# A change to a kernel

A Trainium2 kernel in raw Bass. Each change is traced through the code before it is run; then its result is given, and at the end why.

## The inputs

From the reference program:

~~~python
kernel_name = 'mk_xattn_ffn_d1_seqx_r8_f5f931'
~~~

The reference program's inputs, by name, type and shape:

~~~text
x: float32 [4, 512, 128]
ctx_1024: float32 [4, 77, 128]
L0_xattn_w_q: float32 [128, 128]
L0_xattn_b_q: float32 [128]
L0_xattn_w_kv: float32 [128, 256]
L0_xattn_b_kv: float32 [256]
L0_xattn_w_out: float32 [128, 128]
L0_xattn_b_out: float32 [128]
L0_ffn_gate_w: float32 [8, 128]
L0_ffn_gate_b: float32 [8]
L0_ffn_w1: float32 [8, 128, 176]
L0_ffn_b1: float32 [8, 176]
L0_ffn_w3: float32 [8, 128, 176]
L0_ffn_b3: float32 [8, 176]
L0_ffn_w2: float32 [8, 176, 128]
L0_ffn_b2: float32 [8, 128]
L0_ffn_sw1: float32 [128, 176]
L0_ffn_sb1: float32 [176]
L0_ffn_sw3: float32 [128, 176]
L0_ffn_sb3: float32 [176]
L0_ffn_sw2: float32 [176, 128]
L0_ffn_sb2: float32 [128]
~~~

## The kernel

This version passes the check below. Parts that the changes do not touch are left out, as marked.

~~~python
from contextlib import ExitStack
import concourse.bass as bass
from concourse import mybir
from concourse.alu_op_type import AluOpType as ALU
B, S, D, Z = 4, 512, 128, 77
HEADS, HD = 16, 8
E, HID = 8, 176
P = 128
NT = S // P
HZ = HEADS * Z
NZC = -(-HZ // P)
HZP = NZC * P
HALF = HZ // 2
QUART = HZ // 4
VC = HD + 1
VW_W = HEADS * VC
WIN_HEADS = 11
NFC = -(-(E + 1) * HID // P)
NEC = E * HID // P
FP = NFC * P
BANK = 512
# ... lines 22 to 37 stand in the diff
    st = ExitStack()
    with st:
        def sb(name, cols, dt=f32):
            return st.enter_context(nc.sbuf_tensor(name, [P, cols], dt))
        def bank(name, n=1):
            return st.enter_context(nc.psum_tensor(name, [P, n * BANK], f32))
        def sem(name):
            return st.enter_context(nc.semaphore(name))
# ... lines 46 to 59 stand in the diff
        w3_hi, w3_lo = sb("w3_hi", FP, f32r), sb("w3_lo", FP, f32r)
        w2_hi, w2_lo = sb("w2_hi", FP, f32r), sb("w2_lo", FP, f32r)
        b2_st = sb("b2_st", D, f32r)
        sel = sb("sel", NEC * P, f32r)
# ... lines 64 to 71 stand in the diff
        mhalf = sb("mhalf", B * NT)
        spare = sb("spare", 1)
        xn1, xn2 = sb("xn1", S), sb("xn2", S)
        xt = sb("xt", S)
        q_hi, q_lo = sb("q_hi", S, f32r), sb("q_lo", S, f32r)
# ... lines 77 to 84 left out
        x2t_hi, x2t_lo = sb("x2t_hi", S, f32r), sb("x2t_lo", S, f32r)
        gmax, gsum, grec = sb("gmax", NT), sb("gsum", NT), sb("grec", NT)
        ge, gs, gbias = sb("ge", NT * E), sb("gs", NT * E), sb("gbias", NT * E)
        cgt, ceq = sb("cgt", NT * E * E), sb("ceq", NT * E * E)
        rank, chosen = sb("rank", NT * E), sb("chosen", NT * E)
# ... lines 90 to 100 stand in the diff
        y_sb = sb("y_sb", S)
        ps_lg = bank("ps_lg", 2)
        ps_t = bank("ps_t")
        ps_m = bank("ps_m")
        ps_u, ps_v = bank("ps_u"), bank("ps_v")
        ps_rby = bank("ps_rby", 2)
        ps_rb = ps_rby[:, 0:BANK]
# ... lines 108 to 114 stand in the diff
        def turn_bank(f, g):
            return ps_t if f is not None else (ps_t, ps_u, ps_v)[g]
        def lg_banks(f, half):
            return ps_rby if f is None and half % 2 else ps_lg
        def group(g):
            return range(4 * g, min(4 * g + 4, NZC))
        def routed(n):
            return CHUNKS[n] < NEC
# ... lines 123 to 129 stand in the diff
            return sum(1 for i in chunks if i < n)
        x0_in, x_in = sem("x0_in"), sem("x_in")
        kv_in = sem("kv_in")
        attn_in, wo_in = sem("attn_in"), sem("wo_in")
        ffn_in = sem("ffn_in")
        out_done = sem("out_done")
        pads = sem("pads")
        k_proj, k_bias, k_split = sem("k_proj"), sem("k_bias"), sem("k_split")
        ones_ready, xb_ready = sem("ones_ready"), sem("xb_ready")
        w2_half, w_his, w_split = sem("w2_half"), sem("w_his"), sem("w_split")
        ln1_stats, ln1_mv, ln1_eps, ln1_rstd = (sem(n) for n in ("ln1_stats", "ln1_mv", "ln1_eps", "ln1_rstd"))
# ... lines 141 to 148 stand in the diff
        mx_ready, lg_sub = sem("mx_ready"), sem("lg_sub")
        pt_ps_ready, pt_moved = sem("pt_ps_ready"), sem("pt_moved")
        av_ready, rden_ready, ao_ready = sem("av_ready"), sem("rden_ready"), sem("ao_ready")
        aot_ps_ready, aot_ready, proj_ready, x1_ready = (sem(n) for n in ("aot_ps_ready", "aot_ready", "proj_ready", "x1_ready"))
        x2_ps_ready, x2_ready, x2_hi_ready, x2_lo_ready = (sem(n) for n in ("x2_ps_ready", "x2_ready", "x2_hi_ready", "x2_lo_ready"))
        gate_ready, gchain, gexp_ready, gsub_ready = sem("gate_ready"), sem("gchain"), sem("gexp_ready"), sem("gsub_ready")
        rw_ready, rwt_ps_ready, rwt_ready = (sem(n) for n in ("rw_ready", "rwt_ps_ready", "rwt_ready"))
        u_ready, u_moved = sem("u_ready"), sem("u_moved")
        v_ready, p_ready = sem("v_ready"), sem("p_ready")
        t_ready, rb_ready, pr_ready, h_ready = sem("t_ready"), sem("rb_ready"), sem("pr_ready"), sem("h_ready")
        h_hi_ready = sem("h_hi_ready")
# ... lines 160 to 166 stand in the diff
                both(a, a - 1)
            last(B - 1)
        def spread_keys(engine, kb, k, a):
            return engine.tensor_tensor(kb[:, :].rearrange("p (h z) -> p h z", h=HEADS),
                                        k[:, bass.ds(a * Z, Z)].bitcast(f32).unsqueeze(1).broadcast_to([P, HEADS, Z]),
# ... lines 172 to 174 left out
        def _(sp):
            sp.dma_start(x_all[:, 0:S], x[0, :, :]).then_inc(x0_in, 16)
            sp.dma_start(wkv_sb[:, :], w_kv).then_inc(kv_in, 16)
            sp.dma_start(ctx_sb[:, :], ctx_t).then_inc(kv_in, 16)
# ... lines 179 to 185 stand in the diff
            sp.dma_start(w1_sb[:, 0:(E + 1) * HID], w1).then_inc(ffn_in, 16)
            sp.dma_start(w3_sb[:, 0:(E + 1) * HID], w3).then_inc(ffn_in, 16)
            sp.dma_start(w2_sb[:, 0:FP - D], w2[:, 0:FP - D]).then_inc(ffn_in, 16)
            last = (E + 1) * HID - (NFC - 1) * P
            sp.wait_ge(pads, 5)
            sp.dma_start(w2_sb[0:last, FP - D:FP], w2[0:last, FP - D:FP]).then_inc(ffn_in, 16)
            sp.dma_start(gw_sb[:, 0:E], gate_wt).then_inc(ffn_in, 16)
            for q in range(3):
# ... lines 194 to 202 stand in the diff
            def store(b):
                sp.wait_ge(y_moved, b + 2)
                sp.dma_start(out[b, :, :], y_sb[:, :]).then_inc(out_done, 16)
            fetch(1)
            with sp.Fori(2, B) as b:
# ... lines 208 to 211 left out
            sp.wait_ge(out_done, 16 * (B + 1))
        @block.gpsimd
        def _(pool):
# ... lines 215 to 225 left out
                rstd_step(rstd2[:, :], veps2[:, :]).then_inc(ln2_rstd, 1)
            def keys(a):
# ... lines 228 to 241 stand in the diff
                pool.wait_ge(ln1_rstd, 2)
                pool.tensor_tensor(b2_st[third, :], b2_sb[third, :], b2_st[third, :].bitcast(f32), ALU.subtract).then_inc(w_split, 1)
                pool.wait_ge(w_split, 1)
                for i, (lo, w, hi) in enumerate(((w1_lo, w1_sb, w1_hi), (w3_lo, w3_sb, w3_hi), (w2_lo, w2_sb, w2_hi))):
                    pool.wait_ge(w_his, 2 + i)
                    pool.tensor_tensor(lo[:, :], w[:, :], hi[:, :].bitcast(f32), ALU.subtract).then_inc(w_split, 1)
            def multiply(f, n):
                pool.wait_ge(p_ready, f * NFC + n + 3)
                pool.wait_ge(rb_moved, f * len(AIDED) + before(AIDED, n) + 2)
                pool.wait_ge(h_ready, f * NFC + n - 1)
                pool.tensor_tensor(pr_sb[n % 2][:, :], rb_sb[:, :], p_sb[n % 2][:, :], ALU.mult).then_inc(pr_aided, 1)
            def lower(f, n):
                k = f * NFC + n
                pool.wait_ge(h_hi_ready, f * len(SPLIT) + before(SPLIT, n) + 1)
                pool.wait_ge(down_done, k + 1)
                pool.tensor_tensor(h_lo[n % 3][:, :], h_sb[h_slot(n)][:, :], h_hi[n % 3][:, :].bitcast(f32),
                                   ALU.subtract).then_inc(h_lo_ready, 1)
            def first():
                pool.wait_ge(ln1_eps, 1)
                rstd_step(rstd1[:, 0:NT], veps1[:, 0:NT]).then_inc(ln1_rstd, 1)
# ... lines 262 to 270 stand in the diff
                                   x_all[:, :].rearrange("p (t d) -> p t d", d=D),
                                   vec[:, V_BO:V_BO + D].unsqueeze(1).broadcast_to([P, B * NT, D]),
                                   ALU.add).then_inc(xb_ready, 1)
                pool.wait_ge(ln1_eps, 2)
                rstd_step(rstd1[:, NT:B * NT], veps1[:, NT:B * NT]).then_inc(ln1_rstd, 1)
                weights()
# ... lines 277 to 286 stand in the diff
                rstd2_step(a)
                multiply(f, 10)
# ... lines 289 to 298 stand in the diff
            for s, credit in ((pt_moved, 1), (u_moved, 1), (y_moved, 1), (out_done, 16)):
                act.sem_inc(s, credit)
            act.wait_ge(k_proj, 1)
            act.activation(k_f[:, :], ps_t[:, 0:B * Z], ACT.Identity, bias=bk).then_inc(k_bias, 1)
            def weights(i):
                if i == 0:
                    act.wait_ge(ffn_in, 16 * N_FFN_IN)
                    act.wait_ge(pads, N_PADS)
                    act.activation(w2_sb[:, NEC * P:FP], w2_sb[:, NEC * P:FP], ACT.Copy, scale=0.5).then_inc(w2_half, 1)
                    act.activation(b2_st[:, :], b2_sb[:, :], ACT.Copy).then_inc(w_his, 1)
# ... lines 309 to 311 left out
                act.activation(hi[:, :], w[:, :], ACT.Copy).then_inc(w_his, 1)
            def normalise_2(a, tiles):
                act.wait_ge(ln2_shift, a)
                for t in tiles:
                    act.activation(tile_of(xn2, t), tile_of(x1, t), ACT.Identity,
                                   bias=nmr2[:, t:t + 1], scale=rstd2[:, t:t + 1]).then_inc(xn2_ready, 1)
            def move_xt(a):
                act.wait_ge(xt_ps_ready, a + 1)
                act.activation(xt[:, :], ps_t[:, :], ACT.Copy).then_inc(xt_ready, 1)
# ... lines 321 to 331 stand in the diff
                act.wait_ge(lg_sub, a * 2 * NT + half + 2)
                act.activation(part, part, ACT.Exp).then_inc(exp_done, 1)
            def move_pt(a, t, g, f):
                cols = min(BANK, HZP - g * BANK)
# ... lines 336 to 338 left out
                act.activation(pt[t % 2][:, g * BANK:g * BANK + cols], turn_bank(f, g)[:, 0:cols], ACT.Copy).then_inc(pt_moved, 1)
            def move_aot(a):
                act.wait_ge(aot_ps_ready, a + 1)
                act.activation(aot[:, :], ps_t[:, :], ACT.Identity, bias=bv).then_inc(aot_ready, 1)
            def move_x2(a):
                act.wait_ge(x2_ps_ready, a + 1)
                act.activation(x2t[:, :], ps_t[:, :], ACT.Copy).then_inc(x2_ready, 1)
            def x2_upper(f):
                act.wait_ge(x2_ps_ready, f + 1)
                act.wait_ge(v_ready, f * NFC + 1)
                act.activation(x2t_hi[:, :], ps_t[:, :], ACT.Copy).then_inc(x2_hi_ready, 1)
# ... lines 350 to 352 left out
            def move_rwt(f):
                act.wait_ge(rwt_ps_ready, f + 1)
                act.activation(rwt[:, :], ps_t[:, :], ACT.Copy).then_inc(rwt_ready, 1)
            def u_step(f, n):
                k, c = f * NFC + n, CHUNKS[n]
                act.wait_ge(u_ready, k + 1)
                act.wait_ge(p_ready, k + 1)
                act.activation(u_sb[n % 2][:, :], ps_u[:, :], ACT.Identity, bias=vec[:, V_B1 + c:V_B1 + c + 1]) \
                    .then_inc(u_moved, 1)
            def move_rb(f, n):
                if n not in AIDED:
                    return
                e = f * NEC + n - NSH
                act.wait_ge(rb_ready, e + 1)
                act.wait_ge(pr_aided, f * len(AIDED) + before(AIDED, n) + 1)
                act.activation(rb_sb[:, :], ps_rb[:, :], ACT.Copy).then_inc(rb_moved, 1)
            def tanh_step(f, n):
                act.wait_ge(p_ready, f * NFC + n + 3)
                act.activation(t_sb[n % 2][:, :], p_sb[n % 2][:, :], ACT.Tanh, scale=0.5).then_inc(t_ready, 1)
            def upper(f, n):
                if n not in SPLIT:
                    return
                k = f * NFC + n
                act.wait_ge(h_ready, k + 1)
                act.wait_ge(down_done, k + 1)
                act.activation(h_hi[n % 3][:, :], h_sb[h_slot(n)][:, :], ACT.Copy).then_inc(h_hi_ready, 1)
            def move_y(f):
                act.wait_ge(down_done, f * NFC + NFC + 3)
# ... lines 381 to 392 stand in the diff
                for t in range(NT):
                    for g in range(3):
# ... lines 395 to 404 left out
                tanh_step(0, 0)
            def both(a, f):
# ... lines 407 to 424 stand in the diff
                    move_pt(a, t, 0, f)
                    move_pt(a, t, 1, f)
                    upper(f, n - 1)
# ... lines 428 to 450 left out
                tanh_step(a, 0)
                move_y(f)
# ... lines 453 to 470 stand in the diff
                    dve.bn_stats(stats1[:, 6 * t:6 * t + 6], tile_of(x_all, t)).then_inc(ln1_stats, 1)
            def ln1(tiles):
# ... lines 473 to 479 left out
            def normalise1(part, tiles):
# ... lines 481 to 483 left out
                for t in tiles:
                    dve.tensor_scalar(tile_of(xn1 if part == 0 else x_all, t), tile_of(x_all, t), mv1[:, 2 * t:2 * t + 1],
                                      rstd1[:, t:t + 1], ALU.subtract, ALU.mult).then_inc(ln1_done, 1)
            def q_lower(a):
                dve.wait_ge(q_hi_ready, a + 1)
                dve.scalar_tensor_tensor(q_lo[:, :], ps_m[:, :], bq, q_hi[:, :].bitcast(f32),
                                         ALU.add, ALU.subtract).then_inc(q_lo_ready, 1)
            def logits(a, half, f):
                t, g = divmod(half, 2)
                k = a * 2 * NT + half
                dst = lg[t % 2][:, g * HALF:(g + 1) * HALF].rearrange("p (a h z) -> p a h z", a=2, z=Z)
                m = mx[:, g * 8:g * 8 + 8].rearrange("p (a h) -> p a h", a=2)
                src = lg_banks(f, half)[:, :].rearrange("p (a n) -> p a n", a=2)[:, :, 0:QUART].rearrange("p a (h z) -> p a h z", z=Z)
# ... lines 497 to 499 left out
                if t == 0:
                    dve.tensor_tensor(dst, src, cst[:, C_TRI:C_TRI + Z].unsqueeze(1).unsqueeze(1).broadcast_to([P, 2, 4, Z]),
                                      ALU.subtract).then_inc(lg_masked, 1)
                    src = dst
                    dve.wait_ge(lg_masked, 2 * a + g + 1)
                dve.tensor_reduce(m, src, AX, ALU.max).then_inc(mx_ready, 1)
                dve.wait_ge(mx_ready, k + 2)
                dve.tensor_tensor(dst, src, m.unsqueeze(3).broadcast_to([P, 2, 4, Z]), ALU.subtract).then_inc(lg_sub, 1)
            def normalise(a, pr):
                src = ps_m[:, 0:2 * VW_W].rearrange("p (t h v) -> p t h v", t=2, v=VC)
                rd = rden[:, :].rearrange("p (t h) -> p t h", t=2)
                dve.wait_ge(av_ready, a * NT + 2 * pr + 2)
                dve.reciprocal(rd, src[:, :, :, HD]).then_inc(rden_ready, 1)
                dve.wait_ge(rden_ready, 2 * a + pr + 1)
                dve.tensor_tensor(ao[:, 2 * pr * P:2 * (pr + 1) * P].rearrange("p (t h v) -> p t h v", t=2, v=HD),
                                  src[:, :, :, 0:HD], rd.unsqueeze(3).broadcast_to([P, 2, HEADS, HD]),
                                  ALU.mult).then_inc(ao_ready, 1)
            def residual(a):
                dve.wait_ge(proj_ready, a + 1)
                dve.wait_ge(xb_ready, 1)
                dve.tensor_tensor(x1[:, :], ps_m[:, :], xb_all[:, bass.ds(a * S, S)], ALU.add).then_inc(x1_ready, 1)
            def stats2_step(a):
                dve.wait_ge(x1_ready, a + 1)
                for t in range(NT):
                    dve.bn_stats(stats2[:, 6 * t:6 * t + 6], tile_of(x1, t)).then_inc(ln2_stats, 1)
# ... lines 525 to 557 left out
            def router_softmax(f):
                dve.wait_ge(gexp_ready, f + 1)
                link(f, 2, dve.tensor_reduce(gsum[:, :], tok(ge), AX, ALU.add))
                link(f, 3, dve.reciprocal(grec[:, :], gsum[:, :]))
                link(f, 4, dve.tensor_tensor(tok(gs), tok(ge), per_token(grec), ALU.mult))
                link(f, 5, dve.tensor_tensor(tok(gbias), tok(gs),
                                             vec[:, V_GB:V_GB + E].unsqueeze(1).broadcast_to([P, NT, E]), ALU.add))
            def router_compare(f):
                mine = tok(gbias).unsqueeze(3).broadcast_to([P, NT, E, E])
                others = tok(gbias).unsqueeze(2).broadcast_to([P, NT, E, E])
                dve.tensor_tensor(cgt[:, :].rearrange("p (t e f) -> p t e f", e=E, f=E), others, mine, ALU.is_gt)
                last = dve.tensor_tensor(ceq[:, :].rearrange("p (t e f) -> p t e f", e=E, f=E), others, mine, ALU.is_equal)
                last.then_inc(gchain, 1)
            def router_choose(f):
                dve.wait_ge(gchain, f * LINKS + 6)
                eqt = ceq[:, :].rearrange("p (t n) -> p t n", t=NT)
                link(f, 7, dve.tensor_tensor(eqt, eqt, cst[:, C_LT:C_LT + E * E].unsqueeze(1).broadcast_to([P, NT, E * E]), ALU.mult))
                link(f, 8, dve.tensor_tensor(cgt[:, :], cgt[:, :], ceq[:, :], ALU.add))
                link(f, 9, dve.tensor_reduce(rank[:, :], cgt[:, :].rearrange("p (n f) -> p n f", f=E), AX, ALU.add))
                link(f, 10, dve.tensor_scalar(chosen[:, :], rank[:, :], 2.0, None, ALU.is_lt))
                link(f, 11, dve.tensor_tensor(tok(gs), tok(gs), tok(chosen), ALU.mult))
                link(f, 12, dve.tensor_copy(rw_hi[:, :], gs[:, :]))
                hi = tok(rw_hi).bitcast(f32)
                dve.tensor_copy(rw3[:, :, 0:E], hi)
                dve.tensor_copy(rw3[:, :, 64:64 + E], hi)
                dve.tensor_tensor(rw3[:, :, 32:32 + E], tok(gs), hi, ALU.subtract).then_inc(rw_ready, 1)
            def p_step(f, n):
# ... lines 585 to 591 left out
                dve.scalar_tensor_tensor(p_sb[n % 2][:, :], ps_v[:, :], vec[:, V_B3 + c:V_B3 + c + 1],
                                         u_sb[n % 2][:, :], ALU.add, ALU.mult).then_inc(p_ready, 1)
            def multiply(f, n):
                if n in ALONE:
                    k, e = f * NFC + n, f * NEC + n - NSH
                    dve.wait_ge(h_ready, k - 1)
                    dve.wait_ge(p_ready, k + 3)
                    dve.wait_ge(rb_ready, e + 1)
                    dve.tensor_tensor(pr_sb[n % 2][:, :], ps_rb[:, :], p_sb[n % 2][:, :], ALU.mult).then_inc(pr_ready, 1)
            def gate(f, n):
                k, src = f * NFC + n, p_sb[n % 2]
                if n in ALONE:
                    dve.wait_ge(pr_ready, f * len(ALONE) + before(ALONE, n) + 2)
                if n in AIDED:
                    dve.wait_ge(pr_aided, f * len(AIDED) + before(AIDED, n) + 2)
                if routed(n):
                    src = pr_sb[n % 2]
                dve.wait_ge(t_ready, k + 1)
                dve.wait_ge(down_done, k + 1)
# ... lines 611 to 616 stand in the diff
                normalise1(0, range(0, NT))
# ... lines 618 to 620 left out
                dve.tensor_tensor(k_lo[:, :], k_f[:, :], k_hi[:, :].bitcast(f32), ALU.subtract).then_inc(k_split, 1)
# ... lines 622 to 633 stand in the diff
                        logits(0, 2 * t + 4, None)
# ... lines 635 to 653 left out
            def both(a, f):
# ... lines 655 to 694 left out
                multiply(f, 12)
                gate(f, 12)
# ... lines 697 to 709 stand in the diff
                    if n - 1 in ALONE:
                        multiply(f, n - 1)
                        gate(f, n - 1)
                    p_step(f, n)
                    if n - 1 in AIDED:
# ... lines 715 to 719 left out
        def _(pe):
            pe.sem_inc(v_ready, 1)
            def three(dst, hi, lo, mhi, mlo, start=True, stop=True):
                pe.matmul(dst, hi, mhi, start=start, stop=False)
                pe.matmul(dst, hi, mlo, start=False, stop=False)
                return pe.matmul(dst, lo, mhi, start=False, stop=stop)
            def transposes(src):
                for t in range(NT):
                    last = pe.transpose(tile_of(ps_t, t), tile_of(src, t), ident)
# ... lines 729 to 734 stand in the diff
                    pe.wait_ge(attn_in, 16 * N_ATTN_IN)
                    pe.wait_ge(ln1_done, NT)
                else:
                    pe.wait_ge(xn1_in, 16 * a)
                transposes(xn1).then_inc(xt_ps_ready, 1)
            def queries(a, f):
                pe.wait_ge(xt_ready, a + 1)
# ... lines 742 to 764 stand in the diff
                if half == 0:
                    if f is None:
                        pe.wait_ge(kb_ready, 1)
                        pe.wait_ge(kb_lo_ready, 1)
                    else:
                        pe.wait_ge(kb_ready, 2 * a + 1)
                    pe.wait_ge(q_hi_ready, a + 1)
                    pe.wait_ge(q_lo_ready, a + 1)
                if f is not None:
                    pe.wait_ge(lg_sub, k + 1)
                elif half >= 2:
                    pe.wait_ge(lg_sub, k)
                for i in range(2):
                    cols = slice(g * HALF + i * QUART, g * HALF + (i + 1) * QUART)
                    last = three(lg_banks(f, half)[:, i * BANK:i * BANK + QUART], tile_of(q_hi, t), tile_of(q_lo, t), kb_hi[:, cols], kb_lo[:, cols])
                last.then_inc(lg_ready, 1)
            def turn_probs(a, t, g, f):
                k = a * 3 * NT + 3 * t + g
# ... lines 783 to 789 stand in the diff
                    pe.wait_ge(pt_moved, k - 1)
# ... lines 791 to 800 stand in the diff
                o = (t % 2) * VW_W
                for c in range(NZC):
# ... lines 803 to 809 stand in the diff
                transposes(ao).then_inc(aot_ps_ready, 1)
            def project(a):
                pe.wait_ge(aot_ready, a + 1)
                pe.wait_ge(wo_in, 16)
                for t in range(NT):
                    last = pe.matmul(tile_of(ps_m, t), tile_of(aot, t), wo_sb[:, :], start=True, stop=True)
                last.then_inc(proj_ready, 1)
# ... lines 817 to 819 left out
            def router(a):
                pe.wait_ge(x2_ready, a + 1)
                pe.wait_ge(ffn_in, 16 * N_FFN_IN)
                for t in range(NT):
                    last = pe.matmul(ps_m[:, t * GW:(t + 1) * GW], tile_of(x2t, t), gw_sb[:, :], start=True, stop=True)
                last.then_inc(gate_ready, 1)
            def up_u(f, n):
                k, c = f * NFC + n, CHUNKS[n]
                pe.wait_ge(u_moved, k + 1)
                three(ps_u[:, :], tile_of(w1_hi, c), tile_of(w1_lo, c), x2t_hi[:, :], x2t_lo[:, :]).then_inc(u_ready, 1)
            def up_v(f, n):
                k, c = f * NFC + n, CHUNKS[n]
                pe.wait_ge(p_ready, k + 2)
                three(ps_v[:, :], tile_of(w3_hi, c), tile_of(w3_lo, c), x2t_hi[:, :], x2t_lo[:, :]).then_inc(v_ready, 1)
            def spread(f, n):
                if n == NSH:
                    pe.wait_ge(rwt_ready, f + 1)
                if n - 1 in AIDED:
                    pe.wait_ge(rb_moved, f * len(AIDED) + before(AIDED, n - 1) + 2)
                else:
                    pe.wait_ge(pr_ready, f * len(ALONE) + before(ALONE, n) + 1)
                pe.matmul(ps_rb[:, :], tile_of(sel, CHUNKS[n]), rwt[:, :], start=True, stop=True).then_inc(rb_ready, 1)
            def down(f, n, start=False, stop=False):
# ... lines 843 to 845 left out
                if n in SPLIT:
                    pe.wait_ge(h_lo_ready, f * len(SPLIT) + before(SPLIT, n) + 1)
                else:
                    pe.wait_ge(h_ready, f * NFC + n + 1)
                    return pe.matmul(ps_y[:, :], tile_of(w2_sb, c), h_sb[h_slot(n)][:, :], start=start, stop=stop).then_inc(down_done, 1)
                return three(ps_y[:, :], tile_of(w2_hi, c), tile_of(w2_lo, c), h_hi[n % 3][:, :], h_lo[n % 3][:, :],
                             start=start, stop=stop).then_inc(down_done, 1)
            def bias_and_residual(f):
                pe.wait_ge(rwt_ready, f + 1)
                pe.matmul(ps_y[:, :], b2_st[:, :], rwt[:, :], start=False, stop=False)
                for t in range(NT):
                    pe.matmul(tile_of(ps_y, t), tile_of(x1, t), ident, start=False, stop=False)
# ... lines 858 to 872 stand in the diff
                    for g in range(3):
                        turn_probs(0, t, g, None)
# ... lines 875 to 881 stand in the diff
                start_up(0)
# ... lines 883 to 889 left out
            def both(a, f):
                turn_x(a)
# ... lines 892 to 901 stand in the diff
                up_v(f, 3)
                down(f, 0, start=True)
# ... lines 904 to 910 stand in the diff
                down(f, 1)
                turn_probs(a, 0, 0, f)
                logits(a, 2, f)
                turn_probs(a, 0, 1, f)
# ... lines 915 to 921 stand in the diff
                    spread(f, n - 1)
# ... lines 923 to 925 left out
                    down(f, n - 2)
# ... lines 927 to 933 stand in the diff
                up_v(f, 7)
                turn_probs(a, NT - 1, 1, f)
# ... lines 936 to 942 stand in the diff
                    spread(f, n - 1)
# ... lines 944 to 957 left out
            def last(f):
                for n in range(1, NFC):
                    up_u(f, n)
                    if n >= 4:
# ... lines 962 to 975 stand in the diff
                down(f, 12, stop=True)
            pipeline(pe, first, both, last)
def kernel(**inputs):
    import numpy as np
# ... lines 980 to 982 left out
    f = np.float32
    def rows(v, n):
        flat = np.concatenate([v.reshape(-1), np.zeros(n * P - v.size, f)])
        return flat.reshape(n, P).T
# ... lines 987 to 993 stand in the diff
    w2 = w2.reshape(NFC, P, D).transpose(1, 0, 2).reshape(P, FP)
    b1 = np.concatenate([a["L0_ffn_b1"].reshape(-1), a["L0_ffn_sb1"]])
    b3 = np.concatenate([a["L0_ffn_b3"].reshape(-1), a["L0_ffn_sb3"]])
    vecs = np.concatenate([
        a["L0_xattn_b_q"][:, None], a["L0_xattn_b_kv"][:D, None], a["L0_xattn_b_kv"][D:, None], rows(b1, NFC), rows(b3, NFC),
        np.broadcast_to(a["L0_xattn_b_out"], (P, D)), np.broadcast_to(a["L0_ffn_gate_b"], (P, E)),
    ], axis=1)
    zrow = np.arange(HZP).reshape(NZC, P).T // Z
    consts = np.concatenate([
        np.eye(P, dtype=f),
        (np.arange(P)[:, None] // HD == np.arange(HEADS)).astype(f),
        np.where(np.arange(Z)[None, :] >= np.arange(P)[:, None], f(MASK), f(0)),
        (zrow[:, :, None] == np.arange(HEADS)).astype(f).reshape(P, NZC * HEADS),
        np.broadcast_to(np.tril(np.ones((E, E), f), -1).reshape(-1), (P, E * E)),
# ... lines 1008 to 1014 stand in the diff
    }
    arrays = {k: np.ascontiguousarray(v) for k, v in arrays.items()}
# ... lines 1017 to 1022 left out
~~~

## The check

Each version is built for the chip and then run in the instruction-level simulator with its race detector on. The run must end, and the outputs must be finite and agree with the reference within bounds. A version can fail by a data race, a semaphore race, a deadlock, NaN or inf, wrong values, a read of memory that it has not written, or a refusal by the build. The simulator fills memory that was never written with NaN and refuses most reads of bytes that still belong to an earlier tile. The race detector takes semaphore waits and drains, with what follows from them, as order. Queue order serves between TensorE's matmuls and transposes, except in the row-tile case below; on another engine it does not order a compute instruction's write after an earlier compute instruction's read, whatever the distance. It also counts as data races, when nothing orders them, two engines on one PSUM bank and 32-partition quadrant, reads included; two matmuls from different row tiles of one tiling mode into one bank and quadrant; and two Pool instructions in which different Q7 cores both read or both write the same 16 partitions, the cores being counted from each operand's start partition. A wait on an engine's compute instruction covers its earlier compute instructions. Most reads of SBUF or PSUM bytes last written under another tensor's name are refused, padding included.

## Change 1, to the kernel above

~~~diff
--- before.py
+++ after.py
@@ -22,16 +22,17 @@
 EPS = 1e-5
 MASK = 1e12
 GW = 96
-REP = 3 * Z
 CHUNKS = list(range(NEC, NFC)) + list(range(NEC))
 assert NEC * P == E * HID
+PIECES = [(c, h, max(c * P, h * Z), min((c + 1) * P, (h + 1) * Z)) for h in range(HEADS)
+          for c in range(h * Z // P, ((h + 1) * Z - 1) // P + 1)]
 C_ID, C_HM, C_TRI, C_ZM, C_LT = 0, P, P + HEADS, P + HEADS + Z, P + HEADS + Z + NZC * HEADS
 C_END = C_LT + E * E
 V_BQ, V_BK, V_BV, V_B1, V_B3 = 0, 1, 2, 3, 3 + NFC
 V_BO = V_B3 + NFC
 V_GB = V_BO + D
 V_END = V_GB + E
-def build(nc, x, ctx_t, ctx_rep, w_q, w_kv, w_out, gate_wt, w1, w3, w2, b2, vecs, consts, sel_rows, out):
+def build(nc, x, ctx_t, w_q, w_kv, w_out, gate_wt, w1, w3, w2, b2, vecs, consts, sel_rows, out):
     f32, f32r = mybir.dt.float32, mybir.dt.float32r
     ACT = mybir.ActivationFunctionType
     AX = mybir.AxisListType.X
@@ -46,14 +47,13 @@
         x_all = sb("x_all", B * S)
         xb_all = sb("xb_all", B * S)
         ctx_sb = sb("ctx_sb", B * Z)
-        rep_cur = sb("rep_cur", REP)
         wq_sb = sb("wq_sb", D)
         wkv_sb = sb("wkv_sb", 2 * D)
         wo_sb = sb("wo_sb", D)
         gw_sb = sb("gw_sb", GW)
         cst = sb("cst", C_END)
         vec = sb("vec", V_END)
-        w1_sb, w3_sb, w2_sb = sb("w1_sb", FP), sb("w3_sb", FP), sb("w2_sb", FP)
+        w2_sb = sb("w2_sb", FP)
         b2_sb = sb("b2_sb", D)
         sel_sb = sb("sel_sb", NEC * P)
         w1_hi, w1_lo = sb("w1_hi", FP, f32r), sb("w1_lo", FP, f32r)
@@ -64,8 +64,8 @@
         k_f = sb("k_f", B * Z)
         k_hi, k_lo = sb("k_hi", B * Z, f32r), sb("k_lo", B * Z, f32r)
         kb_hi, kb_lo = sb("kb_hi", HZ, f32r), sb("kb_lo", HZ, f32r)
-        v_sb = sb("v_sb", HZP)
-        vw = sb("vw", NZC * VW_W)
+        v_sb = sb("v_sb", B * D)
+        vw = sb("vw", B * NZC * VW_W)
         stats1, mv1, veps1, rstd1 = sb("stats1", B * NT * 6), sb("mv1", B * NT * 2), sb("veps1", B * NT), sb("rstd1", B * NT)
         stats2, mv2, veps2, rstd2 = sb("stats2", NT * 6), sb("mv2", NT * 2), sb("veps2", NT), sb("rstd2", NT)
         nmr2 = sb("nmr2", NT)
@@ -90,11 +90,11 @@
         rw_hi = sb("rw_hi", NT * E, f32r)
         rw = sb("rw", NT * P)
         rwt = sb("rwt", S, f32r)
-        u_sb = [sb(f"u_sb{i}", S) for i in range(2)]
-        p_sb = [sb(f"p_sb{i}", S) for i in range(2)]
-        t_sb = [sb(f"t_sb{i}", S) for i in range(2)]
+        up_work, tr_work = sb("up_work", 4 * S), sb("tr_work", 4 * S)
+        u_sb, p_sb = ([up_work[:, (i + j) * S:(i + j + 1) * S] for j in range(2)] for i in (0, 2))
+        t_sb, pr_sb = ([tr_work[:, (i + j) * S:(i + j + 1) * S] for j in range(2)] for i in (0, 2))
+        w1_sb, w3_sb = up_work[:, 0:FP], tr_work[:, 0:FP]
         rb_sb = sb("rb_sb", S)
-        pr_sb = [sb(f"pr_sb{i}", S) for i in range(2)]
         h_sb = [sb(f"h_sb{i}", S) for i in range(4)]
         h_hi = [sb(f"h_hi{i}", S, f32r) for i in range(3)]
         h_lo = [sb(f"h_lo{i}", S, f32r) for i in range(3)]
@@ -108,7 +108,7 @@
         ps_y = ps_rby[:, BANK:2 * BANK]
         ident = cst[:, C_ID:C_ID + P]
         bq, bk, bv = (vec[:, v:v + 1] for v in (V_BQ, V_BK, V_BV))
-        vw4 = vw[:, :].rearrange("p (c h v) -> p c h v", c=NZC, h=HEADS)
+        vw4 = vw[:, :].rearrange("p (b c n) -> p b c n", b=B, c=NZC)
         rw3 = rw[:, :].rearrange("p (t n) -> p t n", t=NT)
         def tile_of(ap, t):
             return ap[:, t * P:(t + 1) * P]
@@ -123,7 +123,7 @@
         NSH = NFC - NEC
         def h_slot(n):
             return n % 3 if n else 3
-        SPLIT = list(range(3, 8))
+        SPLIT = list(range(8))
         AIDED = [2, 8, 9, 10, 11]
         ALONE = [n for n in range(NFC) if routed(n) and n not in AIDED]
         def before(chunks, n):
@@ -141,8 +141,9 @@
         ln2_stats, ln2_mv, ln2_eps, ln2_rstd = (sem(n) for n in ("ln2_stats", "ln2_mv", "ln2_eps", "ln2_rstd"))
         ln1_done, ln2_shift = sem("ln1_done"), sem("ln2_shift")
         xn2_ready = sem("xn2_ready")
-        kb_ready, kb_lo_ready, rep_in, xn1_in = sem("kb_ready"), sem("kb_lo_ready"), sem("rep_in"), sem("xn1_in")
-        vp_ready, v_moved, vw_ready = sem("vp_ready"), sem("v_moved"), sem("vw_ready")
+        kb_ready, kb_lo_ready, xn1_in = sem("kb_ready"), sem("kb_lo_ready"), sem("xn1_in")
+        vp_ready, v_moved, vw_zero, vw_zero_rest = (sem(n) for n in ("vp_ready", "v_moved", "vw_zero", "vw_zero_rest"))
+        vw_in, vw_rest_in = sem("vw_in"), sem("vw_rest_in")
         xt_ps_ready, xt_ready = sem("xt_ps_ready"), sem("xt_ready")
         q_ps_ready, q_hi_ready, q_lo_ready = sem("q_ps_ready"), sem("q_hi_ready"), sem("q_lo_ready")
         lg_ready, lg_masked, exp_done = sem("lg_ready"), sem("lg_masked"), sem("exp_done")
@@ -160,7 +161,7 @@
         h_lo_ready, rb_moved, pr_aided = sem("h_lo_ready"), sem("rb_moved"), sem("pr_aided")
         down_done = sem("down_done")
         y_moved = sem("y_moved")
-        N_KV_IN, N_ATTN_IN, N_FFN_IN, N_PADS = 3, 3, 10, 12
+        N_KV_IN, N_ATTN_IN, N_FFN_IN, N_PADS = 3, 2, 10, 12
         def pipeline(engine, first, both, last):
             first()
             with engine.Fori(1, B) as a:
@@ -179,7 +180,6 @@
             sp.dma_start(vec[:, :], vecs).then_inc(kv_in, 16)
             sp.dma_start(cst[:, :], consts).then_inc(attn_in, 16)
             sp.dma_start(wq_sb[:, :], w_q).then_inc(attn_in, 16)
-            sp.dma_start(rep_cur[:, :], ctx_rep[:, 0:REP]).then_inc(attn_in, 16)
             sp.dma_start(x_all[:, S:B * S].rearrange("p (b n) -> p b n", b=B - 1),
                          x[1:B, :, :].rearrange("b p n -> p b n")).then_inc(x_in, 16)
             sp.dma_start(wo_sb[:, :], w_out).then_inc(wo_in, 16)
@@ -194,9 +194,18 @@
                 sp.dma_start(b2_sb[32 * q:32 * q + E + 1, :], b2).then_inc(ffn_in, 16)
             for q in range(2):
                 sp.dma_start(sel_sb[32 * q:32 * q + E, :], sel_rows).then_inc(ffn_in, 16)
+            def place_values(batches, done):
+                n = len(batches)
+                src = v_sb[:, batches[0] * D:(batches[-1] + 1) * D].rearrange("p (b n) -> p b n", b=n)
+                for c, h, r0, r1 in PIECES:
+                    sp.dma_start(vw4[r0 - c * P:r1 - c * P, batches[0]:batches[-1] + 1, c, h * VC:h * VC + HD],
+                                 src[r0 - h * Z:r1 - h * Z, :, h * HD:(h + 1) * HD]).then_inc(done, 16)
+            sp.wait_ge(v_moved, 1)
+            sp.wait_ge(vw_zero, 1)
+            place_values(range(1), vw_in)
+            sp.wait_ge(vw_zero_rest, 1)
+            place_values(range(1, B), vw_rest_in)
             def fetch(b):
-                sp.wait_ge(vp_ready, 3 * b)
-                sp.dma_start(rep_cur[:, :], ctx_rep[:, bass.ds(b * REP, REP)]).then_inc(rep_in, 16)
                 sp.wait_ge(ln1_done, b * NT + NT)
                 sp.wait_ge(xt_ps_ready, b)
                 sp.dma_start(xn1[:, :], x_all[:, bass.ds(b * S, S)]).then_inc(xn1_in, 16)
@@ -228,14 +237,6 @@
                 pool.wait_ge(mx_ready, 2 * NT * a + 1)
                 spread_keys(pool, kb_hi, k_hi, a).then_inc(kb_ready, 1)
                 spread_keys(pool, kb_lo, k_lo, a).then_inc(kb_ready, 1)
-            def values(a, g):
-                c0, n = group(g)[0], len(group(g))
-                pool.wait_ge(v_moved, 3 * a + g + 1)
-                pool.tensor_tensor(vw4[:, c0:c0 + n, :, 0:HD],
-                                   v_sb[:, c0 * P:(c0 + n) * P].rearrange("p (c h v) -> p c h v", c=n, v=HD),
-                                   cst[:, C_ZM + c0 * HEADS:C_ZM + (c0 + n) * HEADS]
-                                   .rearrange("p (c h) -> p c h", c=n).unsqueeze(3).broadcast_to([P, n, HEADS, HD]),
-                                   ALU.mult).then_inc(vw_ready, 1)
             def weights():
                 third = slice(64, 96)
                 pool.wait_ge(w_his, 1)
@@ -262,9 +263,7 @@
                 pool.wait_ge(attn_in, 16 * N_ATTN_IN)
                 pool.wait_ge(k_split, 1)
                 spread_keys(pool, kb_hi, k_hi, 0).then_inc(kb_ready, 1)
-                pool.wait_ge(ones_ready, 1)
-                for g in range(3):
-                    values(0, g)
+                pool.memset(vw[:, NZC * VW_W:B * NZC * VW_W], 0.0).then_inc(vw_zero_rest, 1)
                 pool.wait_ge(x_in, 16)
                 pool.wait_ge(x0_in, 16)
                 pool.tensor_tensor(xb_all[:, :].rearrange("p (t d) -> p t d", d=D),
@@ -277,10 +276,10 @@
                 rstd2_step(0)
             def both(a, f):
                 keys(a)
-                for g in range(3):
-                    values(a, g)
+                lower(f, 0)
+                lower(f, 1)
                 multiply(f, 2)
-                for n in SPLIT:
+                for n in range(2, 8):
                     lower(f, n)
                 multiply(f, 8)
                 multiply(f, 9)
@@ -289,10 +288,10 @@
                 multiply(f, 11)
             def last(f):
                 for n in range(NFC):
+                    if n in AIDED:
+                        multiply(f, n)
                     if n in SPLIT:
                         lower(f, n)
-                    if n in AIDED:
-                        multiply(f, n)
             pipeline(pool, first, both, last)
         @block.scalar
         def _(act):
@@ -321,11 +320,9 @@
             def q_upper(a):
                 act.wait_ge(q_ps_ready, a + 1)
                 act.activation(q_hi[:, :], ps_m[:, :], ACT.Identity, bias=bq).then_inc(q_hi_ready, 1)
-            def move_values(a, g):
-                n = len(group(g)) * P
-                act.wait_ge(vp_ready, 3 * a + g + 1)
-                act.wait_ge(vw_ready, 3 * a + 1)
-                act.activation(v_sb[:, g * BANK:g * BANK + n], (ps_m if g == 1 else ps_t)[:, 0:n], ACT.Copy).then_inc(v_moved, 1)
+            def move_values():
+                act.wait_ge(vp_ready, 1)
+                act.activation(v_sb[0:Z, :], ps_v[0:Z, :], ACT.Copy).then_inc(v_moved, 1)
             def exps(a, half):
                 t, g = divmod(half, 2)
                 part = lg[t % 2][:, g * HALF:(g + 1) * HALF]
@@ -381,12 +378,10 @@
                 act.wait_ge(out_done, 16 * f + 16)
                 act.activation(y_sb[:, :], ps_y[:, :], ACT.Copy).then_inc(y_moved, 1)
             def first():
+                move_values()
                 move_xt(0)
                 q_upper(0)
-                move_values(0, 0)
-                move_values(0, 1)
                 exps(0, 0)
-                move_values(0, 2)
                 exps(0, 1)
                 exps(0, 2)
                 exps(0, 3)
@@ -407,18 +402,18 @@
                 move_xt(a)
                 u_step(f, 1)
                 q_upper(a)
-                move_values(a, 0)
+                upper(f, 0)
                 tanh_step(f, 1)
                 u_step(f, 2)
-                move_values(a, 1)
+                upper(f, 1)
                 tanh_step(f, 2)
                 u_step(f, 3)
                 move_rwt(f)
                 exps(a, 0)
-                move_values(a, 2)
                 move_rb(f, 2)
                 tanh_step(f, 3)
                 exps(a, 1)
+                upper(f, 2)
                 for t in range(NT):
                     n = 4 + t
                     u_step(f, n)
@@ -453,18 +448,18 @@
             def last(f):
                 for n in range(1, NFC):
                     u_step(f, n)
+                    if n == 3:
+                        tanh_step(f, 3)
+                        move_rwt(f)
+                    move_rb(f, n - 1)
                     upper(f, n - 1)
-                    if n > 3:
-                        move_rb(f, n - 1)
-                    tanh_step(f, n)
-                    if n == 3:
-                        move_rwt(f)
-                        move_rb(f, 2)
+                    if n != 3:
+                        tanh_step(f, n)
                 move_y(f)
             pipeline(act, first, both, last)
         @block.vector
         def _(dve):
-            for s, credit in ((lg_sub, 1), (mx_ready, 1), (vw_ready, 1), (p_ready, 2), (pr_ready, 1), (down_done, 3), (rb_moved, 1), (pr_aided, 1)):
+            for s, credit in ((lg_sub, 1), (mx_ready, 1), (p_ready, 2), (pr_ready, 1), (down_done, 3), (rb_moved, 1), (pr_aided, 1)):
                 dve.sem_inc(s, credit)
             def stats1_step(tiles):
                 for t in tiles:
@@ -611,6 +606,7 @@
                 dve.scalar_tensor_tensor(h_sb[h_slot(n)][:, :], t_sb[n % 2][:, :], 1.0, src[:, :],
                                          ALU.add, ALU.mult).then_inc(h_ready, 1)
             def first():
+                dve.memset(vw[:, 0:NZC * VW_W], 0.0).then_inc(vw_zero, 1)
                 dve.wait_ge(x0_in, 16)
                 stats1_step(range(0, NT))
                 ln1(range(0, NT))
@@ -622,12 +618,14 @@
                 dve.wait_ge(attn_in, 16 * N_ATTN_IN)
                 dve.wait_ge(k_split, 2)
                 spread_keys(dve, kb_lo, k_lo, 0).then_inc(kb_lo_ready, 1)
-                dve.tensor_copy(vw4[:, :, :, HD], cst[:, C_ZM:C_ZM + NZC * HEADS].rearrange("p (c h) -> p c h", c=NZC)) \
-                    .then_inc(ones_ready, 1)
                 q_lower(0)
                 logits(0, 0, None)
                 logits(0, 1, None)
                 logits(0, 2, None)
+                dve.wait_ge(vw_zero_rest, 1)
+                dve.wait_ge(vw_zero, 1)
+                dve.tensor_copy(vw[:, :].rearrange("p (b n v) -> p b n v", b=B, v=VC)[:, :, :, HD],
+                                cst[:, C_ZM:C_ZM + NZC * HEADS].unsqueeze(1).broadcast_to([P, B, NZC * HEADS])).then_inc(ones_ready, 1)
                 logits(0, 3, None)
                 for t in range(NT):
                     if t < NT - 2:
@@ -697,13 +695,13 @@
                 router_scores(a)
                 p_step(a, 0)
             def last(f):
+                router_softmax(f)
                 gate(f, 0)
                 p_step(f, 1)
-                router_softmax(f)
+                router_compare(f)
+                router_choose(f)
                 p_step(f, 2)
-                router_compare(f)
                 gate(f, 1)
-                router_choose(f)
                 p_step(f, 3)
                 gate(f, 2)
                 for n in range(4, NFC):
@@ -729,6 +727,9 @@
                 return last
             pe.wait_ge(kv_in, 16 * N_KV_IN)
             pe.matmul(ps_t[:, 0:B * Z], wkv_sb[:, 0:D], ctx_sb[:, :], start=True, stop=True).then_inc(k_proj, 1)
+            for b in range(B):
+                last = pe.matmul(ps_v[0:Z, b * D:(b + 1) * D], ctx_sb[:, b * Z:(b + 1) * Z], wkv_sb[:, D:2 * D], start=True, stop=True)
+            last.then_inc(vp_ready, 1)
             pe.wait_ge(k_bias, 1)
             def turn_x(a):
                 if type(a) is int:
@@ -742,23 +743,6 @@
                 if f is not None:
                     pe.wait_ge(gsub_ready, f + 1)
                 pe.matmul(ps_m[:, :], wq_sb[:, :], xt[:, :], start=True, stop=True).then_inc(q_ps_ready, 1)
-            def values(a, g, f):
-                if g == 0:
-                    if type(a) is not int:
-                        pe.wait_ge(rep_in, 16 * a)
-                    pe.wait_ge(xt_ready, a + 1)
-                elif g == 1:
-                    pe.wait_ge(q_hi_ready, a + 1)
-                    pe.wait_ge(q_lo_ready, a + 1)
-                elif f is not None:
-                    pe.wait_ge(rwt_ready, f + 1)
-                else:
-                    pe.wait_ge(v_moved, 3 * a + 1)
-                dst = ps_m if g == 1 else ps_t
-                for c in group(g):
-                    o = c * P % Z
-                    last = pe.matmul(tile_of(dst, c - 4 * g), rep_cur[:, o:o + P], wkv_sb[:, D:2 * D], start=True, stop=True)
-                last.then_inc(vp_ready, 1)
             def logits(a, half, f):
                 t, g = divmod(half, 2)
                 k = a * 2 * NT + half
@@ -783,7 +767,10 @@
                 if g == 0:
                     pe.wait_ge(exp_done, a * 2 * NT + 2 * t + 2)
                     if t == 0:
-                        pe.wait_ge(v_moved, 3 * a + 3)
+                        if f is None:
+                            pe.wait_ge(xt_ready, 1)
+                        else:
+                            pe.wait_ge(rwt_ready, f + 1)
                 if f is not None:
                     pe.wait_ge(pt_moved, k + 1)
                 elif t > 0:
@@ -791,10 +778,13 @@
                 for c in group(g):
                     last = pe.transpose(tile_of(turn_bank(f, g), c - 4 * g), tile_of(lg[t % 2], c), ident)
                 last.then_inc(pt_ps_ready, 1)
-            def weigh(a, t):
+            def weigh(a, t, f):
                 pe.wait_ge(pt_moved, a * 3 * NT + 3 * t + 4)
                 if t == 0:
-                    pe.wait_ge(vw_ready, 3 * a + 4)
+                    if f is None:
+                        pe.wait_ge(vw_in, 16 * len(PIECES))
+                    else:
+                        pe.wait_ge(vw_rest_in, 16 * len(PIECES))
                     pe.wait_ge(ones_ready, 1)
                 if t == 2:
                     pe.wait_ge(ao_ready, 2 * a + 1)
@@ -803,7 +793,7 @@
                     w0 = 0 if c == 0 else min(c * P // Z, HEADS - WIN_HEADS) * VC
                     w1_ = VW_W if c == 0 else w0 + WIN_HEADS * VC
                     last = pe.matmul(ps_m[:, o + w0:o + w1_], tile_of(pt[t % 2], c),
-                                     vw[:, c * VW_W + w0:c * VW_W + w1_], start=(c == 0), stop=(c == NZC - 1))
+                                     vw[:, bass.ds((a * NZC + c) * VW_W + w0, w1_ - w0)], start=(c == 0), stop=(c == NZC - 1))
                 last.then_inc(av_ready, 1)
             def turn_ao(a):
                 pe.wait_ge(ao_ready, 2 * a + 2)
@@ -858,15 +848,13 @@
             def turn_rw(a, f):
                 pe.wait_ge(rw_ready, f + 1)
                 if a is not None:
-                    pe.wait_ge(v_moved, 3 * a + 1)
+                    pe.wait_ge(xt_ready, a + 1)
                 transposes(rw).then_inc(rwt_ps_ready, 1)
             def first():
                 turn_x(0)
                 queries(0, None)
                 logits(0, 0, None)
                 logits(0, 1, None)
-                for g in range(3):
-                    values(0, g, None)
                 logits(0, 2, None)
                 logits(0, 3, None)
                 for t in range(NT):
@@ -875,7 +863,7 @@
                     if t < NT - 2:
                         logits(0, 2 * t + 4, None)
                         logits(0, 2 * t + 5, None)
-                    weigh(0, t)
+                    weigh(0, t, None)
                 turn_ao(0)
                 project(0)
                 turn_x2(0)
@@ -892,10 +880,8 @@
                 up_u(f, 1)
                 up_v(f, 1)
                 queries(a, f)
-                values(a, 0, f)
                 up_u(f, 2)
                 up_v(f, 2)
-                values(a, 1, f)
                 logits(a, 0, f)
                 up_u(f, 3)
                 turn_rw(a, f)
@@ -904,7 +890,6 @@
                 logits(a, 1, f)
                 spread(f, 2)
                 bias_and_residual(f)
-                values(a, 2, f)
                 up_u(f, 4)
                 spread(f, 3)
                 up_v(f, 4)
@@ -915,7 +900,7 @@
                 down(f, 2)
                 turn_probs(a, 0, 2, f)
                 logits(a, 3, f)
-                weigh(a, 0)
+                weigh(a, 0, f)
                 for t in range(1, NT - 1):
                     n = 4 + t
                     up_u(f, n)
@@ -927,7 +912,7 @@
                     up_v(f, n)
                     turn_probs(a, t, 2, f)
                     logits(a, 2 * t + 3, f)
-                    weigh(a, t)
+                    weigh(a, t, f)
                 up_u(f, 7)
                 spread(f, 6)
                 turn_probs(a, NT - 1, 0, f)
@@ -936,7 +921,7 @@
                 down(f, 5)
                 turn_probs(a, NT - 1, 2, f)
                 up_u(f, 8)
-                weigh(a, NT - 1)
+                weigh(a, NT - 1, f)
                 for n in range(8, NFC):
                     if n > 8:
                         up_u(f, n)
@@ -962,14 +947,15 @@
                         spread(f, n - 1)
                     if n >= 5:
                         down(f, n - 3)
+                    if n == 3:
+                        turn_rw(None, f)
                     up_v(f, n)
                     if n == 2:
                         down(f, 0, start=True)
                     if n == 3:
+                        spread(f, 2)
+                        bias_and_residual(f)
                         down(f, 1)
-                        turn_rw(None, f)
-                        bias_and_residual(f)
-                        spread(f, 2)
                 spread(f, 12)
                 down(f, 10)
                 down(f, 11)
@@ -987,7 +973,6 @@
     x = a["x"].reshape(B, NT, P, D).transpose(0, 2, 1, 3).reshape(B, P, NT * D)
     ctx = a["ctx_1024"].transpose(2, 0, 1)
     ctx_t = ctx.reshape(D, B * Z)
-    ctx_rep = np.concatenate([ctx, ctx, ctx], axis=2).reshape(D, B * REP)
     def up(w, sw):
         return np.concatenate([w.transpose(1, 0, 2).reshape(D, E * HID), sw], axis=1)
     w2 = np.concatenate([a["L0_ffn_w2"].reshape(E * HID, D), a["L0_ffn_sw2"], np.zeros((FP - (E + 1) * HID, D), f)])
@@ -1008,7 +993,7 @@
     ], axis=1)
     sel_rows = np.where(np.arange(NEC * P)[None, :] // HID == np.arange(E)[:, None], f(0.5), f(0))
     arrays = {
-        "x": x, "ctx_t": ctx_t, "ctx_rep": ctx_rep, "w_q": a["L0_xattn_w_q"], "w_kv": a["L0_xattn_w_kv"],
+        "x": x, "ctx_t": ctx_t, "w_q": a["L0_xattn_w_q"], "w_kv": a["L0_xattn_w_kv"],
         "w_out": a["L0_xattn_w_out"], "gate_wt": a["L0_ffn_gate_w"].T,
         "w1": up(a["L0_ffn_w1"], a["L0_ffn_sw1"]), "w3": up(a["L0_ffn_w3"], a["L0_ffn_sw3"]), "w2": w2,
         "b2": np.concatenate([a["L0_ffn_b2"], a["L0_ffn_sb2"][None]]), "vecs": vecs, "consts": consts, "sel_rows": sel_rows,
~~~

### Trace

**Step 1. Hunks in order.**
- Constants: `REP` goes, `PIECES` comes, `ctx_rep` leaves `build`.
- SBUF: `rep_cur` goes. `w1_sb`/`w3_sb` become views of `up_work`/`tr_work`, which also hold `u_sb`, `p_sb`, `t_sb`, `pr_sb`. `v_sb` is [P,512] and `vw` is [P,5760].
- `vw4` gains a batch dimension. `SPLIT` becomes 0..7.
- Semaphores: `rep_in` and `vw_ready` go; `vw_zero`, `vw_zero_rest`, `vw_in`, `vw_rest_in` come. `N_ATTN_IN` becomes 2.
- SP: `place_values` twice; the `rep_cur` fetch goes.
- Pool: `values` goes, a memset of batches 1..3 comes, `lower(f,0..2)` added, order in `last` changed.
- ACT: one `move_values` from `ps_v`; `upper(f,0..2)` added; `last` reordered.
- DVE: memset of batch 0, ones copy for all batches, router moved earlier in `last`.
- PE: V projection into `ps_v`, `values` gone, new waits in `turn_probs`, `turn_rw`, `weigh`, dynamic `vw` slice, `last` reordered.
- Host: `ctx_rep` removed.

**Step 2. Space and shapes.** Words per partition: -231 -3328 -768 +4320 = -7; the eight 512-word buffers equal two of 2048. NFC = 13, so FP = 1664, inside 2048.

**Step 3. Does the overlay race?** `w1_sb` covers u0, u1, p0 and part of p1; `w3_sb` covers t0, t1, pr0 and part of pr1. The first writer of `u_sb` in `up_work` is `u_step(0,0)`, which waits `u_ready`. That comes from a matmul reading `w1_lo`, written by Pool after `pool.wait_ge(w_his, 2 + i)`. PE's own wait is in unprinted lines, but the unchanged read of `w1_lo` needs it. So both readers of `w1_sb` precede the write. `t_sb` is first written after `p_ready`, hence after `v_ready`, whose matmul reads `w3_lo`; `pr_sb` is written later still. Each view stays under one tensor name, so no foreign-name read arises.

**Step 4. V projection.** `ps_v[0:Z, b*D:(b+1)*D]` = ctx_b.T @ W_v, 77 rows by 4×128 = 512 columns, one bank. Each matmul has `start=True`; clearing bits leaves data, as the Trainium skill's PSUM page says, and nothing accumulates there. ACT waits `vp_ready` 1. The next PE write to `ps_v` is `turn_probs(0,0,2,None)`, after PE has waited `exp_done` 2, which ACT gives after `move_values`. Ordered.

**Step 5. PIECES.** HZ = 1232. Nine chunk boundaries (128..1152) fall inside heads, none on a multiple of 77, giving 25 pieces. h=0: c=0, rows 0..77. h=1: c=0 rows 77..128 and c=1 rows 128..154, so destination partitions 77..128 from source 0..51, then 0..26 from 51..77. h=15: rows 1155..1232, c=9, partitions 3..80. Shapes are [rows, n, 8] on both sides; only dim 0 steps partitions. Partitions 80..127 of chunk 9 stay zero, and the ones mask is zero there.

**Step 6. Ordering on `vw`.** SP waits `v_moved`, `vw_zero`, then `vw_zero_rest`. The DVE ones copy waits both zero semaphores and writes column 8 of each 9; the DMAs write columns 0..7. These overlap in time but share no byte. The copy's view is [P,4,160], and its source broadcasts to the same. PE waits `vw_in` ≥ 400 for batch 0 and `vw_rest_in` ≥ 400 afterwards, the whole total of 25 DMAs, so no partial count can satisfy it. `ones_ready` carries both memsets.

**Step 7. The dynamic slice.** Offset (a·10+c)·144+w0. For a=3, c=9: w0 = min(14,5)·9 = 45, offset 39·144+45 = 5661, length 99, end 5760: exactly the buffer. Whether PE has registers to spare for these offsets cannot be read here.

**Step 8. Waits lost with `values`.** In `ps_t`: `turn_rw` now waits `xt_ready` a+1, the last reader of the bank; `turn_probs(a,0,0)` waits `rwt_ready`, or `xt_ready` 1 in the first pass. In `ps_m`: `weigh` overwrites q, but `logits(a,0)` has already waited `q_hi_ready` and `q_lo_ready`. No printed line waits on `rep_in` or `vw_ready` any more.

**Step 9. SPLIT 0..7, reuse.** `upper(f,0)` writes `h_hi[0]`, last read by `down(f-1,6)`; `down_done` ≥ 13f+1 with credit 3 means 13f-2 downs, through chunk 10. n=3 needs down 0 done: threshold 4, less credit, 1. `h_sb` reuse is covered since a finished down implies `h_lo_ready`, hence both readers. Does down 0 read `w2_lo` too early? Its `h_lo_ready` wait covers Pool's earlier `w2_lo`, and `w2_hi` through ACT.

**Step 10. Deadlock in `both`.** DVE's body is unprinted. `upper(f,2)` now stands before `u_step(f,4)`, so `gate(f,2)` must precede `p_step(f,4)`. `tanh_step` overwrites `t_sb[n % 2]` waiting only on `p_ready`, so the passing code already needed gate n before p n+2. The same closes `upper(f,1)` before `u_step(f,3)`. Pool runs keys, lower 0, lower 1, multiply 2. `move_rb(f,2)` precedes `exps(a,1)` and `upper(f,2)`, so gate 2 gets `pr_aided`. PE's down 0 now needs gate 0, upper 0 and lower 0; down 2 stands before `logits(a,3)`, and its old `h_ready` wait already put gate 2 ahead of that.

**Step 11. `last`.** DVE: softmax, gate 0, p1, compare, choose, p2, gate 1, p3, gate 2. ACT: u1, upper 0, tanh 1, u2, upper 1, tanh 2, u3, tanh 3, rwt, rb 2, upper 2. PE at n=3: up_u, turn_rw, up_v, spread 2, bias, down 1. p3 needs u3 and v3; turn_rw needs only choose. tanh 3 follows p3; rwt then releases spread 2, rb 2, Pool multiply 2, gate 2, upper 2, lower 2. Down 2 comes at n=5. No cycle. `start=True` on down 0 at n=2 still precedes the bias matmuls.

**Step 12. Router hazards.** Compare reads `gbias`. `link` is unprinted, but compare had no wait of its own before, and the intervening p step did not cover softmax, so `link` must supply the wait. Choose waits `gchain` 6 itself.

**Step 13. Startup.** DVE waits `vw_zero_rest`; from other engines Pool's memset needs only `ln1_eps`, `attn_in` and `k_split`, all given earlier. SP's waits need nothing from later SP DMAs.

**Step 14. Weighing.** Nothing traced fails. The riskiest new access is PE's read of `vw`, closed by `pe.wait_ge(vw_in, 16 * len(PIECES))`, its rest twin and `ones_ready`. Remaining doubt lies in unprinted DVE order and in register use for the PE offsets. The forecast is a pass.

Verdict before the run: it passes the check (chance of passing: 80 in 100).

### Result

The version passed the check.

## Why change 1 passed

A near version deadlocked:

~~~text
DeadlockException: Deadlock detected!
simulate(): machine quiescent with 23 timeline(s) still parked — deadlock:
  Core 0: PL waits for ACT, ACT waits for DVE, DVE waits for PL.
  The program has branches, so an instruction said to be still to come may never run.
  Core 0: PL is stuck at I-338 (EventSemaphore, just before kernel.py:253): rb_moved (Sem176) is 16 and must be >= 17. ACT I-784 (Activation, kernel.py:365) would add 1, but comes 5 instructions after I-776, where ACT is stuck; 4 more instructions would add to it.
[cut]
~~~

From that version to this one:

~~~diff
--- before.py
+++ after.py
@@ -449,11 +449,11 @@
                 for n in range(1, NFC):
                     u_step(f, n)
+                    if n == 3:
+                        tanh_step(f, 3)
+                        move_rwt(f)
+                    move_rb(f, n - 1)
                     upper(f, n - 1)
-                    if n > 3:
-                        move_rb(f, n - 1)
-                    tanh_step(f, n)
-                    if n == 3:
-                        move_rwt(f)
-                        move_rb(f, 2)
+                    if n != 3:
+                        tanh_step(f, n)
                 move_y(f)
             pipeline(act, first, both, last)
@@ -696,11 +696,11 @@
                 p_step(a, 0)
             def last(f):
+                router_softmax(f)
                 gate(f, 0)
                 p_step(f, 1)
-                router_softmax(f)
+                router_compare(f)
+                router_choose(f)
                 p_step(f, 2)
-                router_compare(f)
                 gate(f, 1)
-                router_choose(f)
                 p_step(f, 3)
                 gate(f, 2)
@@ -948,12 +948,13 @@
                     if n >= 5:
                         down(f, n - 3)
+                    if n == 3:
+                        turn_rw(None, f)
                     up_v(f, n)
                     if n == 2:
                         down(f, 0, start=True)
                     if n == 3:
+                        spread(f, 2)
+                        bias_and_residual(f)
                         down(f, 1)
-                        turn_rw(None, f)
-                        bias_and_residual(f)
-                        spread(f, 2)
                 spread(f, 12)
                 down(f, 10)
~~~

The place most likely to break is the ring over chunk 2, which after the change is in both `SPLIT` and `AIDED`. `upper(f, 2)` waits `h_ready` from `gate(f, 2)`. That gate waits `pr_aided` from Pool's `multiply(f, 2)`, which waits `rb_moved` from `move_rb(f, 2)` on ACT.

In `last`, this version issues `move_rb(f, n - 1)` before `upper(f, n - 1)`, and Pool's `multiply` also stands before `lower`. At n = 3 ACT runs `tanh_step(f, 3)`, `move_rwt(f)`, `move_rb(f, 2)`, then `upper(f, 2)`, so the ring opens. `tanh_step(f, 3)` needs only `p_step(f, 3)`, ahead of `gate(f, 2)` on DVE.

The near version put `upper(f, n - 1)` first and `move_rb(f, 2)` last. Its message shows Pool wanting `rb_moved` at 17. With f = 3, five aided chunks and none before chunk 2, the threshold is 15 + 0 + 2 = 17. ACT I-784 would supply it but comes behind I-776. DVE waits for Pool, so it stands at `gate(f, 2)`, past `p_step(f, 3)`; ACT waits for DVE, so I-776 belongs to `upper(f, 2)` with its wait on `h_ready`.

The old order was harmless while `SPLIT` began at 3, since `upper(f, 2)` returned at once. The rule comes from the code: one engine's wait blocks its later increments. The moved router and PE lines are not needed to open this ring; that combination was not run.

On a chip. No chip run of this version is shown, and a pass in the simulator leaves that open.

The trace in hindsight. The forecast was right. Step 11 decided it for `last`: it lists "rb 2, upper 2" on ACT and follows rwt to spread 2, rb 2, multiply 2, gate 2, upper 2. Step 10 closes the same ring in `both`. Step 10 rested partly on DVE's unprinted `both`, step 12 on the unprinted `link`, and step 3 on a wait of PE that is not printed. The result settles the doubt of step 7 about registers for the dynamic `vw` slice, and shows that the unprinted DVE order does not deadlock in this run.

To carry over. When a list such as `SPLIT` grows to include a chunk already handled by another cross-engine path, check on each engine that the increment feeding that path is issued before the new wait on its result, in the loop and in the epilogue.
